# A change to a kernel

A Trainium2 kernel in raw Bass. Each change is traced through the code before it is run; then its result is given, and at the end why.

## The inputs

From the reference program:

~~~python
kernel_name = 'mk_decoder_preln_d1_seqx_r2_945b1c'
~~~

The reference program's inputs, by name, type and shape:

~~~text
x: float32 [4, 1024, 512]
ctx_1024: float32 [4, 64, 512]
mask_Bx1xSxS2_ik1: int32 [4, 1, 1024, 64]
L0_attn_W_qkv: float32 [512, 1536]
L0_attn_W_out: float32 [512, 512]
L0_attn_b_out: float32 [512]
L0_xattn_Wq: float32 [512, 512]
L0_xattn_bq: float32 [512]
L0_xattn_Wk: float32 [512, 512]
L0_xattn_bk: float32 [512]
L0_xattn_Wv: float32 [512, 512]
L0_xattn_bv: float32 [512]
L0_xattn_Wo: float32 [512, 512]
L0_ffn_w1: float32 [512, 2048]
L0_ffn_b1: float32 [2048]
L0_ffn_w2: float32 [2048, 512]
L0_ffn_b2: float32 [512]
~~~

## The kernel

This version passes the check below. Parts that the changes do not touch are left out, as marked.

~~~python
import concourse.bass as bass
from concourse import mybir
from contextlib import ExitStack
P = 128
BATCH, SEQ, E = 4, 1024, 512
EC = E // P
TILE = 512
NB = TILE // P
TILES = BATCH * SEQ // TILE
TILES_PER_BATCH = SEQ // TILE
KEYS = 64
HEADS, HEAD_DIM = 16, 32
PAIRS = HEADS // 2
HEADS_PER_CHUNK = P // HEAD_DIM
# ... lines 15 to 19 left out
CROSS_SCALE = float(HEAD_DIM) ** -0.5
MASKED = -3.0e38
WARM_UP = 8
# ... lines 23 to 40 stand in the diff
    ALU, ACT, AX = mybir.AluOpType, mybir.ActivationFunctionType, mybir.AxisListType
    def product(pe, out_ap, lhs, rhs, start, stop):
        pe.matmul(out_ap, lhs[1], rhs[0], start=start, stop=False)
        pe.matmul(out_ap, lhs[0], rhs[1], start=False, stop=False)
        return pe.matmul(out_ap, lhs[0], rhs[0], start=False, stop=stop)
    def f(ap):
        return ap.bitcast(fp32)
    def cols(n, width=P):
        return slice(n * width, (n + 1) * width)
# ... lines 50 to 55 left out
    with whole:
        def names(stack):
            def sb(name, shape, dt=fp32):
                return stack.enter_context(nc.sbuf_tensor(name, shape, dt))
            def pair(name, shape):
                return sb(name + "_hi", shape, fp32r), sb(name + "_lo", shape, fp32r)
            def sem(name):
                return stack.enter_context(nc.semaphore(name))
            return sb, pair, sem
        def at(hl, *index):
            return tuple(part[(slice(None),) + index] for part in hl)
        sb, pair, sem = names(whole)
        bank = [whole.enter_context(nc.psum_tensor(f"bank{i}", [P, TILE], fp32)) for i in range(8)]
# ... lines 69 to 73 left out
        raws = sb("raws", [P, 2 * STAGES, E])
# ... lines 75 to 91 left out
        ln1, ln2, ln3 = (tuple(sem(f"{n}_{what}") for what in ("stats", "mv", "ve", "rstd", "ready"))
                         for n in ("ln1", "ln2", "ln3"))
        z1_ready, z2_ready, z3_ready = ln1[4], ln2[4], ln3[4]
        z1T_done, z1T_hi, z1T_lo = sem("z1T_done"), sem("z1T_hi"), sem("z1T_lo")
        z2T_done, z2T_hi, z2T_lo = sem("z2T_done"), sem("z2T_hi"), sem("z2T_lo")
        z3T_done, z3T_hi, z3T_lo = sem("z3T_done"), sem("z3T_hi"), sem("z3T_lo")
        filled = sem("filled")
        b_loaded = sem("b_loaded")
        proj_done, x2_ready = sem("proj_done"), sem("x2_ready")
# ... lines 101 to 109 left out
        def norm_rstd(pool, mv, ve, rstd, ln, t):
            pool.wait_ge(ln[1], NB * (t + 1))
            pool.nop(nofuse=True)
            pool.tensor_scalar(ve[:, :], mv[:, :, 1], LN_EPS, None, ALU.add).then_inc(ln[2], 1)
            pool.wait_ge(ln[2], t + 1)
            pool.tensor_tensor(rstd[:, :], ve[:, :], minus_half[:, :], ALU.pow).then_inc(ln[3], 1)
        def norm_rows(dve, rows_of, mv, rstd, ln, t):
            dve.wait_ge(ln[3], t + 1)
            for i in range(NB):
                dve.tensor_scalar(zn[:, i, :], rows_of(i), mv[:, i, 0:1], rstd[:, i:i + 1],
                                  ALU.subtract, ALU.mult).then_inc(ln[4], 1)
        def transposed_rows(pe, ready, t, i, to_bank, done):
            pe.wait_ge(ready, NB * t + i + 1)
            for c in range(EC):
                last = pe.transpose(bank[to_bank][:, cols(c)], zn[:, i, cols(c)], ident[:, :])
            last.then_inc(done, 1)
        def transpose_high(act, i, from_bank, done, made, t):
            act.wait_ge(done, NB * t + i + 1)
            act.activation(zT[0][:, :, cols(i)], chunks(bank[from_bank][:, :]), ACT.Copy).then_inc(made, 1)
        def transpose_low(dve, i, from_bank, hi_made, made, t):
            dve.wait_ge(hi_made, NB * t + i + 1)
            dve.tensor_tensor(zT[1][:, :, cols(i)], chunks(bank[from_bank][:, :]), f(zT[0][:, :, cols(i)]),
                              ALU.subtract).then_inc(made, 1)
        def transposed_chunks(pe, t, first_bank):
            pe.wait_ge(z1_ready, NB * (t + 1))
            for c in range(EC):
                for i in range(NB):
                    last = pe.transpose(bank[first_bank + c][:, cols(i)], zn[:, i, cols(c)], ident[:, :])
                last.then_inc(z1T_done, 1)
        def chunk_high(act, t, c, first_bank):
            act.wait_ge(z1T_done, EC * t + c + 1)
            act.activation(zT[0][:, c, :], bank[first_bank + c][:, :], ACT.Copy).then_inc(z1T_hi, 1)
# ... lines 142 to 145 left out
        def load_ff_weights(sp, c):
# ... lines 147 to 149 left out
            sp.dma_start(w2_raw[:, s, :], w2[cols(c), :]).then_inc(w2_loaded[s], 16)
        def w1_chunk(c, *k):
            return tuple(w1_parts[(slice(None), c, s) + k] for s in range(2))
        def w1_high(act, c):
            act.wait_ge(w1_loaded[c % STAGES], 16 * (c // STAGES + 1))
            act.activation(w1_chunk(c)[0], w1_raw[:, c % STAGES, :, :], ACT.Copy).then_inc(w1_hi, 1)
# ... lines 156 to 161 left out
        def second_residual(dve, b, i, slot, banks=PROJ_BANK):
            dve.wait_ge(proj_done, NB * b + i + 1)
            dve.tensor_tensor(resid[:, slot, i, :], bank[banks[i]][:, :], resid[:, slot, i, :], ALU.add
                              ).then_inc(x2_ready, 1)
# ... lines 166 to 173 left out
        with layer:
            sb, pair, sem = names(layer)
            def weight_views(n):
                return tuple(w1_parts[:, 2 * m:2 * m + 2, :, :, :].rearrange("p f s c n -> p (f s c n)")
# ... lines 178 to 180 left out
            wq, wo = weight_views(2), weight_views(3)
            x_in = sb("x_in", [P, NB, E])
# ... lines 183 to 189 stand in the diff
            bq_col, bk_col = bias_cols[:, 0:EC], bias_cols[:, EC:2 * EC]
            ctx2 = tuple(q[:, :, :].rearrange("p c (b d k) -> p c b d k", b=BATCH, d=2) for q in qo)
            wk = attn
            values_stored, wo_lo = sem("values_stored"), sem("wo_lo")
            z1_cols = sb("z1_cols", [P, EC, TILE])
            values = [z1_cols[:, b, :] for b in range(BATCH)]
            ahead = [raws[:, i, :] for i in range(NB)]
            turned = raws[:, 0:NB, :].rearrange("p n e -> p (n e)").rearrange(
# ... lines 198 to 231 left out
            with setup:
                sb, pair, sem = names(setup)
                PARTS = 8
# ... lines 235 to 253 left out
                with nc.Block() as block:
# ... lines 255 to 271 left out
                    def _(act):
                        def split_high(n):
# ... lines 274 to 278 left out
                            act.activation(TARGET[n][0], raw(n), ACT.Copy).then_inc(split_hi, 1)
                        def evacuate_high(hl, banks, done, made):
                            act.wait_ge(done, 1)
                            for m in range(EC):
                                act.activation(hl[0][:, m, :], bank[banks + m][:, :], ACT.Copy).then_inc(made, 1)
# ... lines 284 to 300 left out
                    def _(dve):
# ... lines 302 to 305 left out
                        def evacuate_low(hl, banks, hi, made):
                            for m in range(EC):
                                dve.wait_ge(hi, m + 1)
                                dve.tensor_tensor(hl[1][:, m, :], bank[banks + m][:, :], f(hl[0][:, m, :]),
                                                  ALU.subtract).then_inc(made, 1)
                        for n in range(8):
                            split_low(n)
                        for d in range(2):
                            dve.wait_ge(ctx_hi, d + 1)
                            dve.tensor_tensor(ctx2[1][:, :, :, d, :], ctx_raw[:, :, :, :],
                                              f(ctx2[0][:, :, :, d, :]), ALU.subtract).then_inc(ctx_lo, 1)
# ... lines 317 to 334 left out
                        for b in range(BATCH):
                            dve.wait_ge(values_done, b + 1)
# ... lines 337 to 348 stand in the diff
                                           base=0, pattern=[[-1, P]], channel_multiplier=1).then_inc(shaped, 1)
# ... lines 350 to 352 left out
                    def _(pe):
                        def fold(first_chunk, banks, done):
                            for c in range(EC):
# ... lines 356 to 361 left out
                                for m in range(EC):
                                    pe.matmul(bank[banks + m][:, :], part[1][:, n % PARTS, cols(m)],
                                              part[0][:, (n + 1) % PARTS, :], start=False, stop=False)
                                    last = pe.matmul(bank[banks + m][:, :], part[0][:, n % PARTS, cols(m)],
                                                     part[1][:, (n + 1) % PARTS, :], start=False, stop=c == EC - 1)
                                last.then_inc(part_used if c < EC - 1 else done, 1)
                        pe.wait_ge(filled, 1)
# ... lines 369 to 377 left out
                        for b in range(BATCH):
                            pe.wait_ge(wvo_lo, b + 1)
                            for c in range(EC):
                                if b == 0:
                                    pe.wait_ge(split_lo, VALUES_CHUNK + c + 1)
                                last = product(pe, bank[4 + b][:, :], at(ctx2, c, b),
                                               at(part, (VALUES_CHUNK + c) % PARTS), c == 0, c == EC - 1)
                            last.then_inc(values_done, 1)
            both = ExitStack()
            with both:
                sb, pair, sem = names(both)
                yv = pair("yv", [P, EC, TILE])
                HALVES = cols(0, P // 2), cols(1, P // 2)
# ... lines 391 to 394 left out
                keys_now = sb("keys_now", [P, EC, KEYS])
                values_now = sb("values_now", [P, E])
                prob = sb("prob", [P, NB, P])
                probT = pair("probT", [P, TILE])
                nmax, nbias = sb("nmax", [P, NB]), sb("nbias", [P, NB])
                sums, den, rden = sb("sums", [P, NB]), sb("den", [P, NB]), sb("rden", [P, NB])
                mask_loaded, mask_ready = sem("mask_loaded"), sem("mask_ready")
                y_done, s1_done, v_done, pT_done, pv_done = (
# ... lines 403 to 408 stand in the diff
                    sem("s1_rden"), sem("prob_ready"))
                s2_masked, attn_full, attn_lo = sem("s2_masked"), sem("attn_full"), sem("attn_lo")
                keys_done, keys_out, keys_stored = sem("keys_done"), sem("keys_out"), sem("keys_stored")
                kv_loaded, kv_hi, kv_ready = sem("kv_loaded"), sem("kv_hi"), sem("kv_ready")
                x_biased, x1_ready = sem("x_biased"), sem("x1_ready")
                BLOCKS, SECOND = [], []
                for h in range(HEADS_PER_CHUNK):
                    r = cols(h, HEAD_DIM)
                    own, other, low = (
                        part_[cols(at_rows, HEAD_DIM), :, :].rearrange("p (m o) n -> p m o n", o=2)
                        [:, :, h // 2, cols(h % 2, KEYS)]
                        for part_, at_rows in ((kb_hi, h), (kb_hi, (h + 2) % HEADS_PER_CHUNK), (kb_lo, h)))
                    BLOCKS.append(((own, low), keys_now[r, :, :]))
                    SECOND.append((other, keys_now[r, :, :]))
# ... lines 423 to 430 stand in the diff
                        "p (i s n) -> p i s n", i=2, s=2)[:, i % 2, part_, :]
                def key_chunk(m):
                    return bank[KEY_BANK[m // 2]][:, cols(m % 2, BATCH * KEYS)]
# ... lines 434 to 442 left out
                def first(t):
                    return isinstance(t, int) and t == 0
# ... lines 445 to 448 left out
                with nc.Block() as block:
                    @block.sync
                    def _(sp):
# ... lines 452 to 466 left out
                        def step(a, b, par):
# ... lines 468 to 487 left out
                            if b is not None:
                                sp.wait_ge(s2_masked, PAIRS * (b + 1))
                                load_mask(b + 1)
                            if isinstance(a, int) and a == TILES - 1:
                                for i in range(NB):
                                    sp.wait_ge(x1_ready, NB * a + i + 1)
                                    sp.dma_start(x_in[:, i, :], x2_dram[i, :, :]).then_inc(x_loaded[i], 16)
                            else:
                                for i in range(NB):
                                    sp.wait_ge(x1_ready, NB * a + i + 1)
# ... lines 498 to 500 left out
                            else:
                                sp.wait_ge(keys_out, EC)
# ... lines 503 to 507 left out
                        def store_x2(b, slot):
                            for i in range(NB):
                                sp.wait_ge(x2_ready, NB * b + i + 1)
# ... lines 511 to 513 left out
                            for c in range(STAGES):
                                load_ff_weights(sp, c)
# ... lines 516 to 521 stand in the diff
                                               ALU.subtract).then_inc(attn_lo, 1)
                        def step(a, b, par):
                            if first(a):
# ... lines 525 to 527 left out
                            else:
                                pool.wait_ge(z2_ready, NB * a)
                            for i in range(NB):
                                pool.wait_ge(x_loaded[i], 16 * (a + 1))
# ... lines 532 to 539 stand in the diff
                                                       ALU.subtract).then_inc(wo_lo, 1)
                            norm_rstd(pool, mv2, ve2, rstd2, ln2, a)
                            if twice_more(a):
# ... lines 543 to 550 stand in the diff
                        def y_high(a, m):
                            act.wait_ge(y_done, EC * a + m + 1)
                            act.activation(yv[0][:, m, :], bank[m][:, :], ACT.Copy).then_inc(y_hi, 1)
                        def v_high(a, i):
                            act.wait_ge(v_done, NB * a + i + 1)
# ... lines 556 to 562 stand in the diff
                            act.activation(act_in[:, j % 3, :], act_in[:, j % 3, :], ACT.Silu
                                           ).then_inc(attn_full, 1)
                        def keys_high(b):
                            act.wait_ge(kv_loaded, 32 * (b + 1))
                            for hi, source in SECOND + [(hi, source) for (hi, _), source in BLOCKS]:
                                act.activation(hi, source, ACT.Copy).then_inc(kv_hi, 1)
                        def q_high(b, m):
                            act.wait_ge(q_done, EC * b + m + 1)
                            for n, r in enumerate(HALVES):
                                act.activation(qo[n][r, m, :], bank[m][r, :], ACT.Identity,
                                               bias=bq_col[r, m:m + 1]).then_inc(q_hi, 1)
                        def z1_high(c):
                            act.activation(by_blocks(zT[0], c), by_quads(c), ACT.Copy).then_inc(z1T_hi, 1)
                        def step(a, b, par):
# ... lines 577 to 594 left out
                                               ).then_inc(s1_exp, 1)
                            v_high(a, 0)
# ... lines 597 to 605 stand in the diff
                            act.wait_ge(pT_done, a + 1)
                            act.activation(probT[0][:, :], bank[PROB_BANK][:, :], ACT.Copy).then_inc(pT_hi, 1)
                            if b is not None:
# ... lines 609 to 612 left out
                                o_high(b, 2)
                                o_high(b, 3)
                            else:
                                for m in range(EC):
                                    if m % 2 == 0:
                                        act.wait_ge(keys_done, m // 2 + 1)
                                    act.activation(keysT[:, :, m, :], key_chunk(m).rearrange(
# ... lines 620 to 626 stand in the diff
                                q_high(b, m)
                            silu(b, 0)
                            silu(b, 1)
                            q_high(b, 3)
                            silu(b, 2)
                            silu(b, 3)
                            for i in range(2):
                                transpose_high(act, i, FIRST_BANK[i], z3T_done, z3T_hi, 0)
                            o_high(b, 0, LAST_OUT_BANK)
                            silu(b, 4)
                            silu(b, 5)
                            o_high(b, 1, LAST_OUT_BANK)
                            silu(b, 6)
# ... lines 640 to 651 stand in the diff
                        def low(hl, m, from_bank, hi_made, made, value):
                            dve.wait_ge(hi_made, value)
                            dve.tensor_tensor(hl[1][:, m, :], bank[from_bank][:, :], f(hl[0][:, m, :]),
# ... lines 655 to 662 stand in the diff
                                dve.scalar_tensor_tensor(qo[n][HALVES[1 - n], m, :], bank[m][r, :],
                                                         bq_col[r, m:m + 1], f(qo[n][r, m, :]), ALU.add,
                                                         ALU.subtract).then_inc(q_lo, 1)
                        def mask_scores(b, j, banks=SCORE_BANK):
                            dve.wait_ge(s2_done, PAIRS * b + j + 1)
                            if j >= 3:
                                dve.wait_ge(attn_lo, PAIRS * b + j - 2)
                            dve.scalar_tensor_tensor(act_in[:, j % 3, :], bank[banks[j]][:, :], CROSS_SCALE,
                                                     mask_f[:, :], ALU.mult, ALU.mult).then_inc(s2_masked, 1)
                        def x1_rows(i, par):
                            return resid[:, par, i, :]
                        def start_step(b):
                            dve.wait_ge(kv_hi, len(SECOND + BLOCKS) * b + len(SECOND) + HEADS_PER_CHUNK)
                            for (hi, lo), source in BLOCKS[:HEADS_PER_CHUNK]:
                                dve.tensor_tensor(lo, source, f(hi), ALU.subtract).then_inc(kv_ready, 1)
# ... lines 678 to 681 left out
                        def rows_ahead(n, b):
                            if b is not None:
                                dve.wait_ge(z2T_done, NB * (b + 1))
# ... lines 685 to 696 left out
                        def values_low(b):
                            dve.wait_ge(kv_hi, len(SECOND + BLOCKS) * (b + 1))
                            for (hi, lo), source in BLOCKS[HEADS_PER_CHUNK:]:
                                dve.tensor_tensor(lo, source, f(hi), ALU.subtract).then_inc(kv_ready, 1)
                        def step(a, b, par):
# ... lines 702 to 745 left out
                            dve.tensor_scalar(den[:, :], sums[:, :], DEN_EPS, None, ALU.add).then_inc(s1_den, 1)
                            dve.wait_ge(s1_den, a + 1)
                            dve.reciprocal(rden[:, :], den[:, :]).then_inc(s1_rden, 1)
                            dve.wait_ge(s1_rden, a + 1)
                            for i in range(NB):
# ... lines 751 to 761 stand in the diff
                            dve.wait_ge(pT_hi, a + 1)
                            dve.tensor_tensor(probT[1][:, :], bank[PROB_BANK][:, :], f(probT[0][:, :]), ALU.subtract
                                              ).then_inc(pT_lo, 1)
                            if b is not None:
                                mask_scores(b, 7)
                                v_low(a, 2)
                                v_low(a, 3)
                            dve.wait_ge(x_biased, NB * (a + 1))
                            for i in range(NB):
                                dve.wait_ge(pv_done, NB * a + i + 1)
                                if b is not None and not first(b):
                                    dve.wait_ge(x2_stored[i], 16 * b)
                                dve.tensor_tensor(x1_rows(i, par), bank[BLOCK_BANK[i]][:, :], x_in[:, i, :],
                                                  ALU.add).then_inc(x1_ready, 1)
                            dve.wait_ge(x1_ready, NB * (a + 1))
# ... lines 777 to 783 stand in the diff
                            for i in range(NB):
                                dve.bn_aggr(mv2[:, i, :], stats[:, i, :]).then_inc(ln2[1], 1)
                            if twice_more(a):
                                stats_ahead(dve, a + 2, (0, 1))
                            elif not more(a):
# ... lines 789 to 791 left out
                                second_residual(dve, b, 0, 1 - par)
                                second_residual(dve, b, 1, 1 - par)
# ... lines 794 to 800 stand in the diff
                            elif not more(a):
                                next_stats(dve, TILES, (2, 3))
                            if b is not None:
                                second_residual(dve, b, 3, 1 - par)
                        def last_step(b):
                            aggregate(dve, TILES, mv3, ln3)
                            start_step(b)
                            dve.wait_ge(z2T_done, NB * (b + 1))
# ... lines 809 to 814 left out
                            mask_scores(b, 0, LAST_SCORE_BANK)
                            mask_scores(b, 1, LAST_SCORE_BANK)
                            q_low(b, 2)
                            mask_scores(b, 2, LAST_SCORE_BANK)
                            mask_scores(b, 3, LAST_SCORE_BANK)
                            q_low(b, 3)
                            mask_scores(b, 4, LAST_SCORE_BANK)
# ... lines 822 to 837 stand in the diff
                        def project(to_bank, lhs, rhs, done):
                            for c in range(EC):
                                last = product(pe, bank[to_bank][:, :], lhs(c), rhs(c), c == 0, c == EC - 1)
                            last.then_inc(done, 1)
                        def value_rows(i):
                            project(VALUE_BANK[i], lambda c: at(zT, c, cols(i)), lambda c: at(wvo, c), v_done)
                        def cross_scores(m, banks=SCORE_BANK):
                            for n in range(2):
                                j = 2 * m + n
                                pe.matmul(bank[banks[j]][:, :], kb_lo[:, j, :], qo[n][:, m, :],
                                          start=True, stop=False)
                                pe.matmul(bank[banks[j]][:, :], kb_hi[:, j, :], qo[n][:, m, :],
# ... lines 850 to 860 stand in the diff
                            if c == EC - 1:
                                last.then_inc(proj_done, 1)
# ... lines 863 to 870 stand in the diff
                                queries(b, range(EC))
                                if not first(b):
                                    pe.wait_ge(x2_ready, NB * b)
                                pe.wait_ge(kv_ready, len(BLOCKS) * b + HEADS_PER_CHUNK)
                                for m in range(2):
                                    pe.wait_ge(q_lo, 2 * (EC * b + m + 1))
                                    cross_scores(m)
                            for m, c in [(m, 0) for m in range(EC)] + [(m, c) for m in range(EC)
# ... lines 879 to 881 left out
                                if c == 0 and b is not None:
                                    pe.wait_ge(q_lo, 2 * (EC * b + m + 1))
                                last = product(pe, bank[m][:, :], at(wqk, c, cols(m)), at(zT, c),
                                               c == 0, c == EC - 1)
                                if c == EC - 1:
                                    last.then_inc(y_done, 1)
                            if b is not None:
                                pe.wait_ge(s2_masked, PAIRS * b + 4)
                            value_rows(0)
                            pe.wait_ge(y_lo, EC * (a + 1))
                            for i in range(NB):
                                for c in range(EC):
                                    pe.matmul(self_scores(i, slice(None)), yv[0][:, c, cols(i)],
                                              zT_parts[:, :, c, cols(i)], start=c == 0, stop=False)
                                    last = pe.matmul(self_scores(i, 1), yv[1][:, c, cols(i)],
                                                     zT[0][:, c, cols(i)], start=False, stop=c == EC - 1)
                                if i % 2 == 1:
                                    last.then_inc(s1_done, 1)
                            value_rows(1)
# ... lines 901 to 909 stand in the diff
                                value_rows(3)
                            pe.wait_ge(prob_ready, NB * (a + 1))
                            pe.wait_ge(v_lo, NB * a + 1)
                            for i in range(NB):
                                last = pe.transpose(bank[PROB_BANK][:, cols(i)], prob[:, i, :], ident[:, :])
# ... lines 915 to 925 stand in the diff
                                        ).then_inc(pv_done, 1)
                            if b is not None:
                                cross_output(b, 2)
# ... lines 929 to 939 stand in the diff
                                        last = product(pe, key_chunk(m), at(wk, c, cols(m)),
# ... lines 941 to 971 stand in the diff
                            pe.wait_ge(o_lo, EC * b + 1)
# ... lines 973 to 984 stand in the diff
                                    output_share(i, c, LAST_PROJ_BANK)
                        pipeline(pe, step, last_step)
        feed = ExitStack()
        with feed:
            sb, pair, sem = names(feed)
            w2p = pair("w2p", [P, FC, E])
            hid = pair("hid", [P, 4, TILE])
            gelu_out = sb("gelu_out", [P, 2, TILE])
# ... lines 993 to 1009 left out
            with nc.Block() as block:
                @block.sync
                def _(sp):
                    def step(t, more, par):
                        if splits_weights(t):
# ... lines 1015 to 1017 left out
                            for c in range(STAGES, FC):
# ... lines 1019 to 1021 left out
                                if c == STAGES:
                                    for i in range(NB):
                                        sp.wait_ge(x2_ready, NB * (TILES - 1) + i + 1)
# ... lines 1025 to 1042 left out
                def _(pool):
                    def add_bias(t, slot):
                        pool.wait_ge(z3_ready, NB * (t + 1))
# ... lines 1046 to 1073 left out
                def _(act):
                    def step(t, more, par):
# ... lines 1076 to 1087 left out
                        if more:
                            act.wait_ge(z3_turned, TURNS * (t + 1))
                            for c in range(EC):
                                act.activation(zT[0][:, c, :], z3_cols[:, c, :], ACT.Copy).then_inc(z3T_hi, 1)
# ... lines 1092 to 1094 left out
                def _(dve):
                    def step(t, more, par):
                        for c in range(FC):
# ... lines 1098 to 1107 left out
                            if c == FIRST_TURN and more:
                                if splits_weights(t):
                                    dve.wait_ge(z3T_done, NB)
# ... lines 1111 to 1133 left out
                def _(pe):
                    def up(t, c):
# ... lines 1136 to 1139 left out
                        for k in range(EC):
                            last = product(pe, bank[4 + c % 3][:, :], w1_chunk(c, k), at(zT, k),
                                           k == 0, k == EC - 1)
                        last.then_inc(up_done, 1)
                    def down(t, c):
# ... lines 1145 to 1151 left out
                        for i in range(NB):
                            last = product(pe, bank[i][:, :], at(hid, c % 4, cols(i)), at(w2p, c),
# ... lines 1154 to 1194 left out
~~~

## The check

Each version is built for the chip and then run in the instruction-level simulator with its race detector on. The run must end, and the outputs must be finite and agree with the reference within bounds. A version can fail by a data race, a semaphore race, a deadlock, NaN or inf, wrong values, a read of memory that it has not written, or a refusal by the build. The simulator fills memory that was never written with NaN and refuses most reads of bytes that still belong to an earlier tile.

## Change 1, to the kernel above

~~~diff
--- before.py
+++ after.py
@@ -23,18 +23,19 @@
 STAGES = 3
 SQUARE = 32
 LINE = 128
-VALUE_BANK = (5, 6, 7, 0)
+VALUE_BANK = (5, 6, 1, 2)
 SELF_BANK = (4, 3)
 PROB_BANK = 5
-KEY_BANK = (7, 0)
-SCORE_BANK = (4, 5, 6, 7, 1, 2, 3, 4)
-OUT_BANK = (7, 0, 1, 5)
-BLOCK_BANK = (2, 3, 4, 6)
-PROJ_BANK = (7, 0, 1, 5)
-LAST_SCORE_BANK = (6, 7, 4, 5, 2, 6, 3, 4)
-LAST_OUT_BANK = (7, 6, 4, 6)
-LAST_PROJ_BANK = (0, 1, 2, 7)
-FIRST_BANK = (0, 1, 5, 3)
+KEY_BANK = (0, 5)
+SCORE_BANK = (4, 5, 6, 7, 1, 2, 7, 0)
+OUT_BANK = (7, 0, 3, 4, 0, 5, 1, 2)
+BLOCK_BANK = (3, 4, 6, 7)
+TURN_BANK = (0, 5, 1, 2)
+PROJ_BANK = (3, 4, 6, 7)
+LAST_SCORE_BANK = (6, 7, 4, 5, 2, 6, 4, 5)
+LAST_OUT_BANK = (7, 3, 2, 6, 2, 6, 4, 5)
+LAST_PROJ_BANK = (0, 1, 7, 3)
+FIRST_BANK = (0, 1, 4, 5)
 def decoder_layer_program(nc, x, ctxT, mask, wqkvT, woutT, b_out, xwqT, bq, xwkT, bk, xwvT, bv, xwoT,
                           w1, b1, w2, b2, out):
     fp32, fp32r, i32 = mybir.dt.float32, mybir.dt.float32r, mybir.dt.int32
@@ -183,7 +184,9 @@
             bout_row = sb("bout_row", [P, E])
             causal = sb("causal", [P, P])
             kb_hi, kb_lo = pair("kb", [P, PAIRS, P])
-            vb = pair("vb", [P, PAIRS, P])
+            vb = sb("vb", [P, PAIRS, P], fp32r)
+            o_diff = sb("o_diff", [P, 2, TILE])
+            o_rest = raws[:, NB:NB + 2, :]
             qo = pair("qo", [P, EC, TILE])
             attn = pair("attn", [P, 4, TILE])
             bias_cols = sb("bias_cols", [P, LINE])
@@ -337,12 +340,12 @@
                             dve.tensor_tensor(values[b], bank[4 + b][:, :], bv_row[:, :], ALU.add)
                     @block.gpsimd
                     def _(pool):
-                        for blocks in (kb_lo[:, 0:EC, :], kb_lo[:, EC:PAIRS, :], *(part_[:, :, :] for part_ in (kb_hi, *vb))):
+                        for blocks in (kb_lo[:, 0:EC, :], kb_lo[:, EC:PAIRS, :], *(part_[:, :, :] for part_ in (kb_hi, vb))):
                             pool.memset(f(blocks), 0.0).then_inc(filled, 1)
                         pool.memset(ident[:, :], 0.0).then_inc(filled, 1)
                         pool.memset(causal[:, :], 0.0).then_inc(filled, 1)
                         pool.memset(minus_half[:, :], -0.5).then_inc(filled, 1)
-                        pool.wait_ge(filled, 8)
+                        pool.wait_ge(filled, 7)
                         pool.affine_select(out=ident[:, :], in_=ident[:, :], compare_op=ALU.not_equal, fill=1.0,
                                            base=0, pattern=[[-1, P]], channel_multiplier=1).then_inc(shaped, 1)
                         pool.affine_select(out=causal[:, :], in_=causal[:, :], compare_op=ALU.is_ge, fill=MASKED,
@@ -403,6 +406,7 @@
                     sem("y_done"), sem("s1_done"), sem("v_done"), sem("pT_done"), sem("pv_done"))
                 q_done, s2_done, o_done = sem("q_done"), sem("s2_done"), sem("o_done")
                 y_hi, v_hi, pT_hi, q_hi, o_hi = sem("y_hi"), sem("v_hi"), sem("pT_hi"), sem("q_hi"), sem("o_hi")
+                o_rested, o_diffed = sem("o_rested"), sem("o_diffed")
                 y_lo, v_lo, pT_lo, q_lo, o_lo = sem("y_lo"), sem("v_lo"), sem("pT_lo"), sem("q_lo"), sem("o_lo")
                 s1_large, s1_masked, s1_max, s1_bias, s1_exp, s1_den, s1_rden, prob_ready = (
                     sem("s1_large"), sem("s1_masked"), sem("s1_max"), sem("s1_bias"), sem("s1_exp"), sem("s1_den"),
@@ -423,8 +427,8 @@
                 for h in range(HEADS_PER_CHUNK):
                     r = cols(h % 2, KEYS)
                     BLOCKS.append((
-                        tuple(v[r, :, :].rearrange("p (m o) n -> p m o n", o=2)[:, :, h // 2, cols(h, HEAD_DIM)]
-                              for v in vb),
+                        tuple(vb[r, :, :].rearrange("p (m o) n -> p m o n", o=2)[:, :, h // 2, cols(at_cols, HEAD_DIM)]
+                              for at_cols in (h, (h + 2) % HEADS_PER_CHUNK)),
                         values_now[r, :].rearrange("p (m h e) -> p m h e", m=EC, e=HEAD_DIM)[:, :, h, :]))
                 def self_scores(i, part_):
                     return bank[SELF_BANK[i // 2]][:, :].rearrange(
@@ -516,6 +520,22 @@
                         pipeline(sp, step, last_step, peeled=2)
                     @block.gpsimd
                     def _(pool):
+                        def o_low(b, m):
+                            pool.wait_ge(o_rested, 2 * (EC * b + m + 1))
+                            pool.wait_ge(o_diffed, 2 * (EC * b + m + 1))
+                            pool.tensor_tensor(qo[1][:, m, :], o_diff[:, m % 2, :], o_rest[:, m % 2, :], ALU.add
+                                               ).then_inc(o_lo, 1)
+                        def lows(b):
+                            for j in range(4):
+                                silu_low(b, j)
+                            o_low(b, 0)
+                            silu_low(b, 4)
+                            silu_low(b, 5)
+                            o_low(b, 1)
+                            silu_low(b, 6)
+                            silu_low(b, 7)
+                            o_low(b, 2)
+                            o_low(b, 3)
                         def silu_low(b, j):
                             pool.wait_ge(attn_full, PAIRS * b + j + 1)
                             pool.tensor_tensor(attn[1][:, j % 4, :], act_in[:, j % 3, :], f(attn[0][:, j % 4, :]),
@@ -532,8 +552,7 @@
                                 pool.tensor_tensor(x_in[:, i, :], x_in[:, i, :], bout_row[:, :], ALU.add
                                                    ).then_inc(x_biased, 1)
                             if b is not None:
-                                for j in range(8):
-                                    silu_low(b, j)
+                                lows(b)
                             else:
                                 for c in range(EC):
                                     pool.tensor_tensor(wo[1][:, c, :], raw(WO_CHUNK + c), f(wo[0][:, c, :]),
@@ -543,8 +562,7 @@
                                 norm_rstd(pool, mv1, ve1, rstd1, ln1, a + 2)
                         def last_step(b):
                             norm_rstd(pool, mv3, ve3, rstd3, ln3, 0)
-                            for j in range(PAIRS):
-                                silu_low(b, j)
+                            lows(b)
                         pipeline(pool, step, last_step, peeled=2)
                     @block.scalar
                     def _(act):
@@ -556,7 +574,15 @@
                             act.activation(yv[0][:, i, :], bank[VALUE_BANK[i]][:, :], ACT.Copy).then_inc(v_hi, 1)
                         def o_high(b, m, banks=OUT_BANK):
                             act.wait_ge(o_done, EC * b + m + 1)
-                            act.activation(qo[0][:, m, :], bank[banks[m]][:, :], ACT.Copy).then_inc(o_hi, 1)
+                            for n, r in enumerate(HALVES):
+                                act.activation(qo[0][r, m, :], bank[banks[2 * m + n]][r, :], ACT.Copy).then_inc(o_hi, 1)
+                            if m >= 2:
+                                act.wait_ge(o_lo, EC * b + m - 1)
+                            elif not first(b):
+                                act.wait_ge(o_lo, EC * b + m - 1)
+                            for n, r in enumerate(HALVES):
+                                act.activation(o_rest[r, m % 2, :], bank[banks[2 * m + n]][HALVES[1 - n], :], ACT.Copy
+                                               ).then_inc(o_rested, 1)
                         def silu(b, j):
                             act.wait_ge(s2_masked, PAIRS * b + j + 1)
                             act.activation(attn[0][:, j % 4, :], act_in[:, j % 3, :], ACT.Silu)
@@ -597,9 +623,9 @@
                             v_high(a, 1)
                             if b is not None:
                                 o_high(b, 0)
-                                o_high(b, 1)
                                 silu(b, 4)
                                 silu(b, 5)
+                                o_high(b, 1)
                             else:
                                 v_high(a, 2)
                                 v_high(a, 3)
@@ -620,7 +646,7 @@
                                         "p (b k) -> p b k", b=BATCH), ACT.Identity, bias=bk_col[:, m:m + 1]
                                         ).then_inc(keys_out, 1)
                             for i in range(NB):
-                                transpose_high(act, i, BLOCK_BANK[i], z2T_done, z2T_hi, a)
+                                transpose_high(act, i, TURN_BANK[i], z2T_done, z2T_hi, a)
                         def last_step(b):
                             keys_high(b)
                             for m in range(3):
@@ -640,12 +666,12 @@
                             silu(b, 7)
                             act.wait_ge(b_loaded, 32)
                             act.activation(gelu_table, b1_col[:, 0:1], ACT.Gelu)
-                            transpose_high(act, 2, FIRST_BANK[2], z3T_done, z3T_hi, 0)
+                            for i in range(2, NB):
+                                transpose_high(act, i, FIRST_BANK[i], z3T_done, z3T_hi, 0)
+                            o_high(b, 2, LAST_OUT_BANK)
+                            o_high(b, 3, LAST_OUT_BANK)
                             w1_high(act, 0)
                             w1_high(act, 1)
-                            o_high(b, 2, LAST_OUT_BANK)
-                            o_high(b, 3, LAST_OUT_BANK)
-                            transpose_high(act, 3, FIRST_BANK[3], z3T_done, z3T_hi, 0)
                         pipeline(act, step, last_step)
                     @block.vector
                     def _(dve):
@@ -655,8 +681,15 @@
                                               ALU.subtract).then_inc(made, 1)
                         def v_low(a, i):
                             low(yv, i, VALUE_BANK[i], v_hi, v_lo, NB * a + i + 1)
-                        def o_low(b, m, banks=OUT_BANK):
-                            low(qo, m, banks[m], o_hi, o_lo, EC * b + m + 1)
+                        def o_difference(b, m, banks=OUT_BANK):
+                            if m >= 2:
+                                dve.wait_ge(o_lo, EC * b + m - 1)
+                            elif not first(b):
+                                dve.wait_ge(o_lo, EC * b + m - 1)
+                            for n, r in enumerate(HALVES):
+                                dve.wait_ge(o_hi, 2 * (EC * b + m) + n + 1)
+                                dve.tensor_tensor(o_diff[r, m % 2, :], bank[banks[2 * m + n]][r, :], f(qo[0][r, m, :]),
+                                                  ALU.subtract).then_inc(o_diffed, 1)
                         def q_low(b, m):
                             for n, r in enumerate(HALVES):
                                 dve.wait_ge(q_hi, 2 * (EC * b + m) + n + 1)
@@ -751,11 +784,13 @@
                                 dve.tensor_scalar(prob[:, i, :], prob[:, i, :], rden[:, i:i + 1], None, ALU.mult
                                                   ).then_inc(prob_ready, 1)
                             if b is not None:
-                                for i in range(2):
-                                    v_low(a, i)
-                                    o_low(b, i)
-                                for j in range(4, 7):
-                                    mask_scores(b, j)
+                                v_low(a, 0)
+                                o_difference(b, 0)
+                                v_low(a, 1)
+                                mask_scores(b, 4)
+                                mask_scores(b, 5)
+                                o_difference(b, 1)
+                                mask_scores(b, 6)
                             else:
                                 for i in range(NB):
                                     v_low(a, i)
@@ -777,7 +812,7 @@
                             dve.nop(nofuse=True)
                             for i in range(NB):
                                 if b is not None and i in (1, 2):
-                                    o_low(b, i + 1)
+                                    o_difference(b, i + 1)
                                 dve.bn_stats(stats[:, i, :], x1_rows(i, par)).then_inc(ln2[0], 1)
                             dve.wait_ge(ln2[0], NB * (a + 1))
                             dve.nop(nofuse=True)
@@ -794,7 +829,7 @@
                             if b is not None:
                                 second_residual(dve, b, 2, 1 - par)
                             for i in range(NB):
-                                transpose_low(dve, i, BLOCK_BANK[i], z2T_hi, z2T_lo, a)
+                                transpose_low(dve, i, TURN_BANK[i], z2T_hi, z2T_lo, a)
                             if twice_more(a):
                                 stats_ahead(dve, a + 2, (2, 3))
                                 aggregate(dve, a + 2, mv1, ln1)
@@ -822,16 +857,16 @@
                             mask_scores(b, 5, LAST_SCORE_BANK)
                             for i in range(2):
                                 transpose_low(dve, i, FIRST_BANK[i], z3T_hi, z3T_lo, 0)
-                            o_low(b, 0, LAST_OUT_BANK)
+                            o_difference(b, 0, LAST_OUT_BANK)
                             mask_scores(b, 6, LAST_SCORE_BANK)
                             mask_scores(b, 7, LAST_SCORE_BANK)
-                            o_low(b, 1, LAST_OUT_BANK)
-                            transpose_low(dve, 2, FIRST_BANK[2], z3T_hi, z3T_lo, 0)
+                            o_difference(b, 1, LAST_OUT_BANK)
+                            for i in range(2, NB):
+                                transpose_low(dve, i, FIRST_BANK[i], z3T_hi, z3T_lo, 0)
+                            o_difference(b, 2, LAST_OUT_BANK)
+                            o_difference(b, 3, LAST_OUT_BANK)
                             w1_low(dve, 0)
                             w1_low(dve, 1)
-                            o_low(b, 2, LAST_OUT_BANK)
-                            o_low(b, 3, LAST_OUT_BANK)
-                            transpose_low(dve, 3, FIRST_BANK[3], z3T_hi, z3T_lo, 0)
                         pipeline(dve, step, last_step, peeled=2)
                     @block.tensor
                     def _(pe):
@@ -850,11 +885,14 @@
                                           start=False, stop=True).then_inc(s2_done, 1)
                         def cross_output(b, m, banks=OUT_BANK):
                             pe.wait_ge(attn_lo, PAIRS * b + 2 * m + 2)
-                            for n in range(2):
-                                j = 2 * m + n
-                                last = product(pe, bank[banks[m]][:, :], at(vb, j), at(attn, j % 4),
-                                               n == 0, n == 1)
+                            for j in (2 * m, 2 * m + 1):
+                                pe.matmul(bank[banks[j]][:, :], vb[:, j, :], attn[1][:, j % 4, :], start=True, stop=False)
+                                last = pe.matmul(bank[banks[j]][:, :], vb[:, j, :], attn[0][:, j % 4, :],
+                                                 start=False, stop=True)
                             last.then_inc(o_done, 1)
+                        def outputs_out(b, m):
+                            pe.wait_ge(o_rested, 2 * (EC * b + m + 1))
+                            pe.wait_ge(o_diffed, 2 * (EC * b + m + 1))
                         def output_share(i, c, banks=PROJ_BANK):
                             last = product(pe, bank[banks[i]][:, :], at(qo, c, cols(i)), at(wo, c),
                                            c == 0, c == EC - 1)
@@ -863,8 +901,8 @@
                         def queries(b, chunks_):
                             pe.wait_ge(z2T_lo, NB * (b + 1))
                             for m in chunks_:
-                                if m < 2 and not first(b):
-                                    pe.wait_ge(x2_ready, NB * b - 2 + m)
+                                if m == 3 and not first(b):
+                                    pe.wait_ge(x2_ready, NB * b - 3)
                                 project(m, lambda c: at(wq, c, cols(m)), lambda c: at(zT, c), q_done)
                         def step(a, b, par):
                             if b is not None:
@@ -901,9 +939,10 @@
                             if b is not None:
                                 pe.wait_ge(kv_ready, len(BLOCKS) * (b + 1))
                                 cross_output(b, 0)
-                                cross_output(b, 1)
                                 cross_scores(2)
                                 pe.wait_ge(s1_masked, NB * (a + 1))
+                                cross_output(b, 1)
+                                outputs_out(b, 0)
                                 cross_scores(3)
                             else:
                                 value_rows(2)
@@ -915,11 +954,12 @@
                             last.then_inc(pT_done, 1)
                             if b is not None:
                                 for i in (2, 3):
-                                    pe.wait_ge(o_lo, EC * b + i - 1)
+                                    pe.wait_ge(s2_masked, PAIRS * b + i + 3)
                                     value_rows(i)
                             pe.wait_ge(pT_lo, a + 1)
                             if b is not None:
                                 pe.wait_ge(s2_masked, PAIRS * (b + 1))
+                                outputs_out(b, 1)
                             for i in range(NB):
                                 pe.wait_ge(v_lo, NB * a + max(i, 1) + 1)
                                 product(pe, bank[BLOCK_BANK[i]][:, :], at(probT, cols(i)), at(yv, i), True, True
@@ -929,11 +969,14 @@
                                 cross_output(b, 3)
                                 if first(b):
                                     pe.wait_ge(wo_lo, EC)
-                                for i in range(3):
-                                    for c in range(EC):
-                                        if i == 0:
-                                            pe.wait_ge(o_lo, EC * b + c + 1)
-                                        output_share(i, c)
+                                for early in (True, False):
+                                    for i in range(3):
+                                        for c in (0, 1) if early else (2, 3):
+                                            if i == 0:
+                                                pe.wait_ge(o_lo, EC * b + c + 1)
+                                            if c == 0:
+                                                pe.wait_ge(x1_ready, NB * a + i + 1)
+                                            output_share(i, c)
                             else:
                                 for m in range(EC):
                                     for c in range(EC):
@@ -941,31 +984,32 @@
                                                        at(ctx2, c, slice(None), 0), c == 0, c == EC - 1)
                                     if m % 2 == 1:
                                         last.then_inc(keys_done, 1)
-                            for i in range(NB):
-                                transposed_rows(pe, z2_ready, a, i, BLOCK_BANK[i], z2T_done)
+                                pe.wait_ge(keys_out, EC)
+                            for i in range(NB):
+                                transposed_rows(pe, z2_ready, a, i, TURN_BANK[i], z2T_done)
                             if b is not None:
                                 for c in range(EC):
                                     output_share(3, c)
                         def last_step(b):
                             queries(b, range(3))
                             pe.wait_ge(kv_ready, len(BLOCKS) * b + HEADS_PER_CHUNK)
+                            pe.wait_ge(x2_ready, NB * b)
                             pe.wait_ge(q_lo, 2 * (EC * b + 1))
                             cross_scores(0, LAST_SCORE_BANK)
                             queries(b, [3])
-                            pe.wait_ge(x2_ready, NB * b)
                             pe.wait_ge(q_lo, 2 * (EC * b + 2))
                             cross_scores(1, LAST_SCORE_BANK)
                             for i in range(2):
                                 transposed_rows(pe, z3_ready, 0, i, FIRST_BANK[i], z3T_done)
                             pe.wait_ge(q_lo, 2 * (EC * b + 3))
-                            pe.wait_ge(s2_masked, PAIRS * b + 2)
+                            pe.wait_ge(s2_masked, PAIRS * b + 1)
                             cross_scores(2, LAST_SCORE_BANK)
                             pe.wait_ge(kv_ready, len(BLOCKS) * (b + 1))
+                            pe.wait_ge(q_lo, 2 * (EC * b + 4))
+                            pe.wait_ge(s2_masked, PAIRS * b + 2)
                             cross_output(b, 0, LAST_OUT_BANK)
-                            pe.wait_ge(q_lo, 2 * (EC * b + 4))
                             pe.wait_ge(s2_masked, PAIRS * b + 4)
                             cross_scores(3, LAST_SCORE_BANK)
-                            transposed_rows(pe, z3_ready, 0, 2, FIRST_BANK[2], z3T_done)
                             pe.wait_ge(s2_masked, PAIRS * b + 6)
                             cross_output(b, 1, LAST_OUT_BANK)
                             pe.wait_ge(z3T_lo, 2)
@@ -973,12 +1017,14 @@
                             for i in range(NB):
                                 output_share(i, 0, LAST_PROJ_BANK)
                             pe.wait_ge(s2_masked, PAIRS * (b + 1))
+                            for i in range(2, NB):
+                                transposed_rows(pe, z3_ready, 0, i, FIRST_BANK[i], z3T_done)
                             pe.wait_ge(o_lo, EC * b + 2)
                             for i in range(NB):
                                 output_share(i, 1, LAST_PROJ_BANK)
                             cross_output(b, 2, LAST_OUT_BANK)
+                            pe.wait_ge(z3T_lo, 4)
                             cross_output(b, 3, LAST_OUT_BANK)
-                            transposed_rows(pe, z3_ready, 0, 3, FIRST_BANK[3], z3T_done)
                             for c in (2, 3):
                                 pe.wait_ge(o_lo, EC * b + c + 1)
                                 for i in range(NB):
~~~

### Trace

1. Hunks in order.
- Bank tables: values, keys, scores, blocks and projections move; `OUT_BANK` and `LAST_OUT_BANK` get eight entries; `TURN_BANK` is new.
- Buffers: `vb` becomes one fp32r tensor; `o_diff` is new; `o_rest = raws[:, NB:NB + 2, :]`.
- Setup: one memset fewer, so `filled` goes 8 to 7.
- Semaphores: `o_rested` and `o_diffed` are new.
- `BLOCKS`: the value low part goes to columns of head `(h + 2) % 4` of `vb`.
- Pool: `o_low` and `lows` are added.
- Act: `o_high` is split in halves and copies the rest; orders change; `w1_high` moves later.
- DVE: `o_low` becomes `o_difference`; orders change.
- PE: `cross_output` uses two banks per m; `outputs_out` is new; waits and projection order change.

2. Is the arithmetic kept? Heads h=0,1 land in j=2m with high columns 0–63 and low columns 64–127; h=2,3 land in j=2m+1 with high 64–127 and low 0–63. Bank `banks[2m]` then holds high products in rows 0–63 and low ones in 64–127; `banks[2m+1]` is the mirror. `o_high` copies the own half to `qo[0][r]` and the other half to `o_rest[r]`. `o_difference` leaves the rounding remainder, and Pool adds the two. The sum is the old output. All Pool operands are in SBUF, and the two DVE tensor inputs start at the same partition.

3. Counts: two halves of `kb_lo`, then `kb_hi`, `vb`, `ident`, `causal`, `minus_half` give 7, which is `pool.wait_ge(filled, 7)`. Space: `vb` loses 8·128·4 = 4096 bytes per partition, and `o_diff` adds 2·512·4 = 4096.

4. Do Act and DVE collide on an output bank? For n=0, DVE reads rows 0–63 of `banks[2m]` after `o_hi` reaches 8b+2m+1, while Act's rest copy reads rows 64–127. For n=1 the halves swap. The Trainium skill's PSUM page says that different quadrants of one bank may be accessed together, so these do not collide.

5. Bank reuse in a middle step. Scores j=0..3 use 4,5,6,7; y uses 0..3. `value_rows(0)` writes bank 5 after `s2_masked` 8b+4. Output 0 takes 7 and 0: score 3 is masked and y is read by `y_lo`. Scores 4 and 5 take 1 and 2. Output 1 takes 3 and 4 after `s1_masked`. Scores 6 and 7 take 7 and 0 after `outputs_out(b, 0)`. Values 2 and 3 take 1 and 2 after `s2_masked` 8b+5 and 8b+6. Blocks take 3,4 after `outputs_out(b, 1)`, 6 after `v_lo` 2, and 7 after `s2_masked` 8b+8. Output 2 takes 0 and 5, the latter freed by `pT_lo`; output 3 takes 1 and 2 after `v_lo` 4.
Projections 0..2 use 3,4,6 after each `x1_ready`; turns use 0,5,1,2 after `o_lo` 4b+4. Share 3 uses bank 7 after `z2_ready`, which follows all of `x1_ready`. The next queries reuse bank 3 after `x2_ready` NB*b-3, and the others after `z2T_lo`.

6. Can the middle step stall? Act does `o_high(0)`, `silu(4)`, `silu(5)`, `o_high(1)`. DVE does difference 0, masks 4 and 5, difference 1, mask 6. PE needs only output 0 to be read before scores 6 and 7. Pool does lows 0–3, `o_low(0)`, lows 4–5, `o_low(1)`. Output 1 needs `attn_lo` 8b+4, which precedes `o_low(0)`. `o_high(2)` waits for `o_lo` 4b+1. `silu(4)` rewrites attn slot 0 only after `o_high(0)` saw `o_done`, and `silu(6)` comes after `o_high(1)`. No cycle appears; the unprinted Act lines near 609 are not relied on.

7. `o_rest` and `o_diff` have two slots: m=2 waits for `o_lo` 4b+1, m=3 for 4b+2, and the next tile's m=0 for 4(b+1)-1. Their own reuse is therefore closed.

8. b is None: keys use banks 0 and 5, and `pe.wait_ge(keys_out, EC)` precedes the turn transposes. `TURN_BANK` 1 and 2 held values 1 and 2, already waited by `v_lo` 4.

9. Last step, banks. Scores 0 and 1 use 6,7 and then 4,5. Scores 2 use 2 and 6 after `s2_masked` +1; output 0 takes 7 and 3 after `q_lo` and `s2_masked` +2; scores 3 take 4 and 5 after +4. Output 1 takes 2 and 6 after +6. Shares use 0,1,7,3 after `z3T_lo` 2 and `o_lo` 1. Transposes 2 and 3 take 4 and 5 after +8; output 2 takes 2 and 6 after `o_lo` 2; output 3 takes 4 and 5 after `z3T_lo` 4. Act and DVE follow this order, so no stall is visible.

10. Who else owns the bytes of `o_rest`? `raws` is `[P, 2 * STAGES, E]`, six rows with STAGES = 3, allocated in `whole`, so it lives into the feed part. `ahead` and `turned` use rows 0–3; `o_rest` uses rows 4 and 5. The feed weights are staged as `w1_raw[:, c % STAGES, :, :]` and `w2_raw[:, s, :]`: three stages each of 512 floats, which is six rows. Their definitions are among the lines left out, but size and name fit `raws` exactly; this is an inference.

11. When are those rows filled? The sync side of this block has `for c in range(STAGES): load_ff_weights(sp, c)` after `store_x2`, so the loads of all three stages are issued before the feed block starts. The feed loop begins at `range(STAGES, FC)`. Under any split into w1 and w2 stages, rows 4 and 5 are targets of these loads.

12. Could an unprinted wait put the loads after the last `o_low`? The sync code has no changed line, so it cannot wait for `o_rested` or `o_diffed`. In the old Act order `w1_high(act, 0)` and `w1_high(act, 1)` stood before `o_high(b, 2)`, so loads 0 and 1 could not wait for `o_lo` of m=2 or 3 without hanging the passing kernel.

13. In the new last step, Act writes `o_rest[r, m % 2, :]` for m=0..3, and its only waits there are `o_done` and `o_lo`. None waits for `w1_loaded` or `w2_loaded`. Pool's read waits for `o_rested` and `o_diffed` only. `w1_high` now stands after all four, so its load wait orders nothing before them. With the step 10 layout, a weight DMA into row 4 or 5 and Act's write or Pool's read are unordered. The DMA runs on its own engines, and the Trainium skill's DMA page gives only the completion semaphore as its ordering.

14. Weighing: banks, counts and waits close. The one open place is `o_rest` in `raws` rows 4 and 5, against the feed weight prefetch of the last step. The detector should report this as a data race before any value is compared; the residual doubt is the unprinted definition of `w1_raw` and `w2_raw`. Forecast: a data race.

Verdict before the run: it fails with a data race (chance of passing: 36 in 100).

### Result

The version failed with a data race.

~~~text
RaceCondition: Single-core race (core 0)
WRITE(raws) without proper synchronization with prior op WRITE(raws) that updates w2_loaded1 to 16, but this WRITE only waited on w2_loaded1 >= 0. The prior op is SDMA packets on HWDGE queue of SP (qSPDynamicHW) engines 0,1,2,3,4,5,6,7,8,9,10,11,12,13,14,15 (#283 on engine 0).
Prior Instruction I-1000 :  SP DMACopy out=[dt.float32@raws_set+2048:[[3072, 128], [1, 512]]] in=[dt.float32@in_w2_set+65536:[[512, 128], [1, 512]]] queue=qSPDynamicHW mode=Copy oob_is_err=True cce_op=AluOpType.bypass single_packet=False ant_dge_precooked=True  update:S[w2_loaded1]+=16
Current Instruction I-1903 : ACT Activation wait:S[o_lo]>=27 out=[dt.float32@raws_set+2048:[[3072, 64], [1, 512]]] in=[dt.float32@bank7_set+32768:[[512, 64], [1, 512]], 0, 1, 0] func=ActivationFunctionType.Copy  update:S[o_rested]++1
~~~

## Trying a fix

Steps 10 to 13 found it: I-1000 is the prefetch of stage 1, `w2_loaded1` to 16, into `raws+2048`, row 4. I-1903 is `o_high` with b=7, m=0, whose `o_lo` wait is 4*7-1=27, writing `o_rest` there. In the last step the rests need other bytes.

~~~diff
--- before.py
+++ after.py
@@ -392,4 +392,6 @@
                 yv = pair("yv", [P, EC, TILE])
                 HALVES = cols(0, P // 2), cols(1, P // 2)
+                def rest(banks, r, m):
+                    return f(yv[0][r, m % 2, :]) if banks is LAST_OUT_BANK else o_rest[r, m % 2, :]
                 act_in = sb("act_in", [P, 3, TILE])
                 keysT = act_in[:, 0:2, :].rearrange("p s (b c k) -> p (s b) c k", b=BATCH // 2, c=EC)
@@ -521,20 +523,20 @@
                     @block.gpsimd
                     def _(pool):
-                        def o_low(b, m):
+                        def o_low(b, m, banks=OUT_BANK):
                             pool.wait_ge(o_rested, 2 * (EC * b + m + 1))
                             pool.wait_ge(o_diffed, 2 * (EC * b + m + 1))
-                            pool.tensor_tensor(qo[1][:, m, :], o_diff[:, m % 2, :], o_rest[:, m % 2, :], ALU.add
+                            pool.tensor_tensor(qo[1][:, m, :], o_diff[:, m % 2, :], rest(banks, slice(None), m), ALU.add
                                                ).then_inc(o_lo, 1)
-                        def lows(b):
+                        def lows(b, banks=OUT_BANK):
                             for j in range(4):
                                 silu_low(b, j)
-                            o_low(b, 0)
+                            o_low(b, 0, banks)
                             silu_low(b, 4)
                             silu_low(b, 5)
-                            o_low(b, 1)
+                            o_low(b, 1, banks)
                             silu_low(b, 6)
                             silu_low(b, 7)
-                            o_low(b, 2)
-                            o_low(b, 3)
+                            o_low(b, 2, banks)
+                            o_low(b, 3, banks)
                         def silu_low(b, j):
                             pool.wait_ge(attn_full, PAIRS * b + j + 1)
@@ -563,5 +565,5 @@
                         def last_step(b):
                             norm_rstd(pool, mv3, ve3, rstd3, ln3, 0)
-                            lows(b)
+                            lows(b, LAST_OUT_BANK)
                         pipeline(pool, step, last_step, peeled=2)
                     @block.scalar
@@ -582,5 +584,5 @@
                                 act.wait_ge(o_lo, EC * b + m - 1)
                             for n, r in enumerate(HALVES):
-                                act.activation(o_rest[r, m % 2, :], bank[banks[2 * m + n]][HALVES[1 - n], :], ACT.Copy
+                                act.activation(rest(banks, r, m), bank[banks[2 * m + n]][HALVES[1 - n], :], ACT.Copy
                                                ).then_inc(o_rested, 1)
                         def silu(b, j):
~~~

The last step then leaves rows 4 and 5 to the prefetch. `yv` is dead there: its last readers precede the `o_done` that Act awaits, through `v_lo` and the PE order. Middle steps keep `o_rest`; the prefetch raised no report against them. No bytes or counts are added, and `f` keeps the rest unrounded. Risks are a left-out use of `yv`, the build's view of fp32 writes to it, and `LAST_PROJ_BANK` now using bank 3, which the feed part rewrites. A pass is more likely than not. Chance of passing: 70 in 100.

The patched version was refused by the build.

~~~text
DOES NOT COMPILE: [INTERNAL_ERROR] [NCC_INLA001] Unhandled exception with message: === BIR verification failed ===
Reason: Instruction output is consumed by FP32r matmult I-3353 but is not rounded to FP32r
Instruction: I-1903
Opcode: Activation
Instruction Source: (Activation: I-1903)Source Kernel "kernel:"File "kernel.py",line 586
Output index: 0
Argument AP:
Access Pattern: [[2048,64],[1,512]]
Offset: 0
Memory Location: {yv_hi}@SB<0,193152>(128x8192)#Internal DebugInfo: <yv_hi||[128, 4, 512]>
[cut]
~~~

### A second try, on top of the first

The first cause was not refuted, since no run took place, but the patch fell short: it chose a buffer of the wrong dtype. I-1903 is again the Act copy of `o_high` in the last step, and its output is now `yv_hi` at offset 0. `yv` is an fp32r pair, read by the `yv[0]` matmuls, such as the block products; I-3353 is likely one of these. The build wants every compute output into such a tensor rounded to fp32r, whatever the order of events, and `f(yv[0][r, m % 2, :])` is an fp32 view. Rounding would lose the rest. The message is cut after the location. A plain fp32 buffer is needed: `x_in`, whose rows 0 and 1 are likely last read by the third norm, before `z3_ready`.

~~~diff
--- before.py
+++ after.py
@@ -393,5 +393,5 @@
                 HALVES = cols(0, P // 2), cols(1, P // 2)
                 def rest(banks, r, m):
-                    return f(yv[0][r, m % 2, :]) if banks is LAST_OUT_BANK else o_rest[r, m % 2, :]
+                    return x_in[r, m % 2, :] if banks is LAST_OUT_BANK else o_rest[r, m % 2, :]
                 act_in = sb("act_in", [P, 3, TILE])
                 keysT = act_in[:, 0:2, :].rearrange("p s (b c k) -> p (s b) c k", b=BATCH // 2, c=EC)
~~~

`x_in` is plain fp32 with rows of 512 elements, so the build's rounding rule does not apply. PE waits for `z3_ready` of rows 0 and 1 in `transposed_rows` before `cross_output(b, 0, LAST_OUT_BANK)`, and Act writes only after that `o_done`, so the norm's reads come first. No space or count changes. Risks are a left-out later use of `x_in`, a norm that does not read it as assumed, and the moved `LAST_PROJ_BANK` in the feed part. Chance of passing: 73 in 100.

The patched version passed the check.

The pass bears out that keeping the rests off the prefetched rows cures the race, in the simulator; the patched version was not run on a chip. The middle steps keep `o_rest`, no wait is added and nothing of the change is given up. That `x_in` is free after the third norm was a guess at left-out lines. Try 2's "every compute output" is false: `pool.memset(f(blocks), 0.0)` writes fp32r blocks through an fp32 view and builds. Its "Rounding would lose the rest" is too strong: rounding would drop only low bits of the rest, and Pool's sum goes into `qo[1]`, which is fp32r anyway.

## Why change 1 failed

A DMA prefetch and scratch in its target bytes must be ordered by waits or an explicit drain: the scratch's last use comes before the load is issued, or its first write comes after the load has completed and the loaded data has been read for the last time. Before the change the printed lines had no scratch in those rows in this block, which protected the prefetch.

A second rule showed in try 1: an fp32r tensor that matmuls read refuses an unrounded Activation result, even in a step where it is dead.

A chip would be harmed. By the Trainium skill's DMA page, only the full completion count shows that data has landed. Without that wait, either the weights overwrite the copied low products, or those products overwrite staged w2. Even a load that finished early would be destroyed.

The trace in hindsight. The forecast was right. Steps 10 to 13 decided it, and they hold.

Step 8 is false in a detail: with `VALUE_BANK = (5, 6, 1, 2)`, banks 1 and 2 held values 2 and 3, not 1 and 2; `v_lo` 4 covers them all the same. Step 2's "The sum is the old output" is not exact: the new matmuls also add the low-times-low product, which `product` leaves out.

Step 10 rested on left-out definitions of `w1_raw` and `w2_raw`. The message settles row 4 as the target of w2 chunk 1; row 5 as stage 2 remains an inference. Step 11's issue point, inside the sync stream's last step, is likewise only likely from the fragments.

Step 13 left open whether the partner was Act's write or Pool's read; the reported one is Act's first rest copy of the last step, m = 0. The patched version keeps the bank and count plan of steps 2 to 9 and passed, so no second fault of that plan showed. The build's refusal in between came from try 1's buffer, not from the change.

To carry over. When a change places scratch in an existing staging buffer, list every DMA that prefetches into those rows for the next phase, especially in a peeled last step. Check that waits or explicit drains, direct or through other engines, put the scratch's last use before the load is issued, or its first write after the last read of what was loaded. When moving the scratch, check the dtype of its new home as well as its lifetime.
